# A change to a kernel

A Trainium2 kernel in raw Bass. Each change is traced through the code before it is run; then its result is given, and at the end why.

## The inputs

The reference program's inputs, by name, type and shape:

~~~text
x: float32 [16, 128, 1024]
ctx_4096: float32 [16, 128, 1024]
g_xattn: float32 [1]
g_ffn: float32 [1]
L0_xattn_weight: float32 [128, 128, 3]
L0_ffn_gate_w: float32 [1024, 8]
L0_ffn_up_w: float32 [1024, 2048]
L0_ffn_down_w: float32 [2048, 1024]
L0_ffn_fc1_w: float32 [1024, 512]
L0_ffn_fc2_w: float32 [512, 1024]
L0_ffn_expert_w: float32 [512, 512]
L0_ffn_ln_gamma: float32 [1024]
L0_ffn_ln_beta: float32 [1024]
~~~

## The kernel

This version passes the check below. Parts that the changes do not touch are left out, as marked.

~~~python
from contextlib import ExitStack
import concourse.bass as bass
from concourse import mybir
ALU = mybir.AluOpType
ACT = mybir.ActivationFunctionType
AX = mybir.AxisListType
F32 = mybir.dt.float32
F16 = mybir.dt.float16
BF16 = mybir.dt.bfloat16
I32 = mybir.dt.int32
RMAX = bass.bass_isa.ReduceOp.max
RADD = bass.bass_isa.ReduceOp.add
P = 128
# ... lines 14 to 19 left out
WX, WG, WF1, WUP, W2E, WDN = range(6)
LO, HI = 0, 1
def flamingo_block(nc, x, ctx, g_xattn, g_ffn, w_xattn, w_gate, w_up, w_down, w_fc1, w_fc2,
                   w_expert, ln_gamma, ln_beta, out):
    B, C, T = x.shape
    INT = w_up.shape[1]
    LAT = w_fc1.shape[1]
    NE = w_gate.shape[1]
    KB = T // P
    IT = INT // P
    LT = LAT // P
    BB = 4
    NB = B // BB
    TOK = BB * C
    UT = LT + IT
    HALF = T // 2
    G = 3
    NR = 4
    CH = T // 32
    UIN = 16 * G * G
    with ExitStack() as es:
# ... lines 41 to 44 left out
        def sem(name):
            return es.enter_context(nc.semaphore(name))
        pair_dram = nc.dram_tensor("pair_scratch", (UT, P, 2 * KB * P), F16, kind="Internal").ap()
        side_dram = nc.dram_tensor("side_scratch", (B * T + 2,), F32, kind="Internal").ap()
# ... lines 49 to 55 stand in the diff
        w2_raw = sb("w2", [P, LT, T], F32)
        w2 = w2_raw[:, :, :].bitcast(F16).rearrange("p l (s h) -> p l s h", s=2)
        gate = sb("gate", [P, KB, 2 * NE], F16)
        wx = sb("wx", [P, G, 2, P], F16)
        xT_f = sb("xT", [P, KB * TOK], F32)
# ... lines 61 to 68 left out
        lgb = sb("lgb", [P, LT * TOK + 2 * T], F32)
# ... lines 70 to 72 left out
        bet = lgb[:, LT * TOK + T:]
# ... lines 74 to 77 left out
        home = sb("home", [P, BB, T], F32)
# ... lines 79 to 81 left out
        hi_tmp = work[:, 1, :].bitcast(F16).rearrange("p (b h) -> p b h", b=2)
        y = sb("y", [P, T], F32)
        scr_a = sb("scr", [P, T], F32)
        sides_a = sb("sides", [P, T + 2], F32)
        side_a = sb("sim_side", [P, T + 2], F32)
        squares = [y[:, :].bitcast(BF16), sides_a[:, 0:T].bitcast(BF16)]
# ... lines 88 to 91 left out
        scr = [scr_a[:, :], spare[3][:, 0:T]]
# ... lines 93 to 97 left out
        sim_self = [ring_f[:, 3, :], bet]
# ... lines 99 to 110 left out
        amx = sb("amx", [P, 8], F32)
        fro = sb("fro", [P, LT + IT], F32)
        amr = sb("amr", [P, 8], F32)
        wexp = sb("wexp", [P, 8], I32)
        wsc = sb("wsc", [P, 8], F32)
# ... lines 116 to 122 left out
        LX, L1, LY = range(3)
# ... lines 124 to 141 left out
        dnraw_in = [sem(f"dnraw_in{k}") for k in range(IT)]
# ... lines 143 to 149 left out
        ring_in = [sem(f"ring_in{k}") for k in range(NR)]
        stg_out = [sem(f"stg_out{k}") for k in range(NR)]
# ... lines 152 to 154 left out
        amax_rdy, amax_all = sem("amax_rdy"), sem("amax_all")
        scale_rdy = sem("scale_rdy")
# ... lines 157 to 159 left out
        eT_done, eT_rdy = sem("eT_done"), sem("eT_rdy")
        w2_done, w2_out, w2_rdy = sem("w2_done"), sem("w2_out"), sem("w2_rdy")
# ... lines 162 to 168 stand in the diff
        pads_rdy = sem("pads_rdy")
        sums_done, s0_rdy, nrm_rdy, simo_rdy = sem("sums_done"), sem("s0_rdy"), sem("nrm_rdy"), sem("simo_rdy")
        var_rdy = [sem(f"var_rdy{k}") for k in range(3)]
# ... lines 172 to 178 stand in the diff
        relu_rdy, sq_hid, h_hi, h_rdy = sem("relu_rdy"), sem("sq_hid"), sem("h_hi"), sem("h_rdy")
        l_hi, l_rdy = sem("l_hi"), sem("l_rdy")
        gate_done, rw_rdy = sem("gate_done"), sem("rw_rdy")
        s_done, r_done, s_evac, r_evac = sem("s_done"), sem("r_done"), sem("s_evac"), sem("r_evac")
# ... lines 183 to 202 stand in the diff
            def ahead(value):
                return value if isinstance(value, int) else sp.snap(sp.to_reg(value))
# ... lines 205 to 220 left out
            def unfold_into(j):
                for g in range(G):
                    for k in range(G):
                        p0 = (k - P * g) % G
                        c0 = (P * g + p0) // G
                        num = (P - p0 + G - 1) // G
                        sp.dma_start(U[j % 2][p0:p0 + G * (num - 1) + 1:G, g, :, :],
                                     fp[j][c0:c0 + num, :, k:k + T]).then_inc(u_in[j % 2], 16)
            def sims_into(q, b):
                side = side_dram[bass.ds(q * T + 1, T + 1)].rearrange("(a t) -> a t", a=1)
                same = self_dram[bass.ds(q * T, T)].rearrange("(a t) -> a t", a=1)
                sp.dma_start(sim_side[b][:, 0:T + 1], side.broadcast_to([P, T + 1])).then_inc(sim_in[b], 16)
                sp.dma_start(sim_self[b], same.broadcast_to([P, T])).then_inc(sim_in[b], 16)
            def phase_a_loads(m, j):
# ... lines 235 to 237 left out
                rows, combined, hidden = ahead(32 * (m + 1)), ahead(q), ahead(IT * m)
                sp.wait_ge(f_rdy, f_count)
                sp.wait_ge(pads_rdy, pad_count)
                if j > 0:
                    sp.wait_ge(p_done, used)
                else:
                    sp.wait_ge(up_done, used)
# ... lines 245 to 251 stand in the diff
                if 1 <= j < BB - 1:
                    sp.wait_ge(home_rdy, BB * m + j)
                    load_x(m, j + 1, (j + 1) % 2)
            def first_unfold(j):
                sp.wait_ge(f_rdy, j + 1)
                sp.wait_ge(pads_rdy, 1)
                if j >= 2:
                    sp.wait_ge(p_done, 2 * (j - 1))
# ... lines 260 to 262 left out
            def first_sims(j):
                b = j % 2
# ... lines 265 to 271 stand in the diff
                sims_into(j, b)
            def up_half(n, phase_a, first=False):
                m = n + 1
                for t in range(UT):
                    if t == 0:
                        sp.wait_ge(p_done, 2 * BB * m)
                    if t == G:
                        sp.wait_ge(rs_rdy[L1], BB * m)
                    if t >= NR:
                        sp.wait_ge(up_done, UT * n + t - NR + 1)
                    if first and t < LT:
                        sp.wait_ge(fc1_out[t], 16)
                    elif first:
# ... lines 285 to 295 stand in the diff
                            load_ctx(m, 0)
                            sp.wait_ge(home_rdy, BB * m - 1)
                            load_x(m, 0, 0)
                            if not first:
# ... lines 300 to 311 stand in the diff
            sp.dma_start(g_col[:, 1:2], g_ffn.rearrange("(a b) -> a b", a=1).broadcast_to([P, 1]))\
                .then_inc(g_in, 16)
# ... lines 314 to 330 left out
            first_sims(0)
            first_sims(1)
# ... lines 333 to 345 stand in the diff
                up_half(n, True)
                for j in range(BB):
                    phase_a_loads(n + 1, j)
            up_half(NB - 1, False)
            sp.wait_ge(out_done, 16 * B)
        @block.gpsimd
        def _(pool):
            def products(m, j):
                q = BB * m + j
                pool.wait_ge(ctx_in, 16 * (q - BB + 1))
                if j > 0:
                    pool.wait_ge(prod_used, 2 * q - 1)
                else:
                    pool.wait_ge(u_in[0], UIN * (q - 2))
                pool.tensor_tensor(sides_a[:, 0:T - 1], scr[0][:, 0:T - 1], scr[0][:, 1:T], ALU.mult)
                pool.memset(sides_a[:, T - 1:T], 0.0)
                pool.drain().then_inc(prod1, 1)
                pool.tensor_tensor(scr[0], scr[0], scr[0], ALU.mult).then_inc(prod0, 1)
# ... lines 364 to 366 left out
            def pads(m):
                pool.wait_ge(part_rdy, m + 1)
                pad(0)
                pool.drain().then_inc(pads_rdy, 1)
            def finish(n, j):
# ... lines 372 to 374 left out
                pool.tensor_tensor(y[:, :], y[:, :], home[:, j, :], ALU.add)
                pool.drain().then_inc(y_fin, 1)
            def keep(m, j):
# ... lines 378 to 388 stand in the diff
            pool.memset(fold[:, :], 0.0)
# ... lines 390 to 403 left out
            for j in range(BB):
# ... lines 405 to 410 left out
                if j == 2:
                    pool.wait_ge(amax_rdy, 1)
                    pool.partition_all_reduce(amr[:, WX:WG + 1], amx[:, WX:WG + 1], P, RMAX)\
# ... lines 414 to 446 stand in the diff
                    if phase_a:
                        keep(n + 1, j)
            up_half(0, first=True)
            down_half(0, True)
            with pool.Fori(1, NB - 1) as n:
                up_half(n)
# ... lines 453 to 455 left out
        def _(act):
            def std(k, q):
                act.wait_ge(var_rdy[k], q + 1)
# ... lines 459 to 462 left out
            def f_pairs(m, j):
# ... lines 464 to 466 left out
                act.wait_ge(rs_rdy[LX], q + 1)
# ... lines 468 to 476 left out
                act.activation(scr[b], x_buf[j] if first else work[:, j % 2, :], ACT.Identity,
                               bias=rs[:, LX, 1:2] if not first else rs_x[:, 1, j:j + 1],
                               scale=rs[:, LX, 0:1] if not first else rs_x[:, 0, j:j + 1])
                act.drain()
                act.activation(fp[j if first else 0][:, 0, 1:T + 1], scr[b], ACT.Copy).then_inc(f_hi, 1)
            def x1_normal(m, j):
                first = isinstance(m, int) and m == 0
                q = BB * m + j
                act.wait_ge(rs_rdy[L1], q + 1)
                act.activation(scr[j % 2 if first else 0], x_buf[j] if first else work[:, j % 2, :],
                               ACT.Identity, bias=rs[:, L1, 1:2], scale=rs[:, L1, 0:1]).then_inc(xn_rdy, 1)
            def xt_his(m, j, h):
                bank = psM[:, :] if isinstance(m, int) and m == 0 else psP[:, h, :]
                act.wait_ge(tr_done, 2 * (BB * m + j) + h + 1)
                act.activation(xT[:, 4 * h:4 * h + 4, 0, P * j:P * j + P],
                               bank.rearrange("p (k t) -> p k t", k=4), ACT.Copy).then_inc(xt_hi, 1)
            def finish(n, j):
                q = BB * n + j
                std(LY, q)
                act.wait_ge(rs_rdy[LY], q + 1)
                act.activation(y[:, :], y[:, :], ACT.Identity, bias=rs[:, LY, 1:2],
                               scale=rs[:, LY, 0:1]).then_inc(y_nrm, 1)
# ... lines 499 to 501 left out
            def take_s(n, j, phase_a):
                act.wait_ge(s_done, BB * n + j + 1)
                if not (isinstance(n, int) and BB * n + j == 0):
                    act.wait_ge(out_done, 16 * (BB * n + j))
                act.activation(y[:, :], psS[:, :], ACT.Copy, scale=c_s).then_inc(s_evac, 1)
            def up_half(n, phase_a, first=False):
                m = n + 1
                for t in range(UT):
                    if first and t < NR:
                        for it in range(NR * t, NR * t + NR):
                            tile_hi(it)
                            if it > 0:
                                tile_out(it - 1)
                        if t == NR - 1:
                            tile_out(IT - 1)
                    if first and t == LT + 8:
                        for k in range(NR):
                            act.wait_ge(stg_out[k], 16 * (IT // NR))
                    act.wait_ge(up_done, UT * n + t + 1)
                    bank = up_bank[t % NR]
                    if t < LT:
                        act.activation(lat[:, t, 0, :], bank, ACT.Copy, scale=2.0 ** LAT_SHIFT)\
                            .then_inc(l_hi, 1)
                    else:
                        i = IT * n + t - LT
                        buf = hbuf[:, t % 2, :]
                        if t >= LT + 2:
                            act.wait_ge(h_rdy, i - 1)
                        act.activation(buf, bank, ACT.Relu, scale=2.0 ** HID_SHIFT).then_inc(relu_rdy, 1)
                        act.wait_ge(sq_hid, i + 1)
                        act.activation(hT[:, t - LT, 0, :], buf, ACT.Copy).then_inc(h_hi, 1)
                    if phase_a and t == SUMS_T + 1:
# ... lines 534 to 561 stand in the diff
                    act.wait_ge(stg_out[it % NR], 16 * (it // NR))
                act.activation(staging[:, it % NR, 0, :, :], up_raw[:, :, P * it:P * it + P], ACT.Copy,
                               scale=wsc[:, WUP:WUP + 1]).then_inc(stg_hi, 1)
            def tile_out(it):
                act.wait_ge(stg_rdy, it + 1)
                act.dma_start(pair_dram[LT + it], staging[:, it % NR].rearrange("p s k i -> p (s k i)"))\
                    .then_inc(stg_out[it % NR], 16)
            def down_half(n, phase_a):
# ... lines 570 to 585 left out
            def load_up(k):
                act.dma_start(up_raw[:, k, :], w_up[k * P:(k + 1) * P, :]).then_inc(upraw_in[k], 16)
            def up_squares(k):
                n = UP_ORDER.index(k)
                act.wait_ge(upraw_in[k], 16)
                if n >= 2:
                    act.wait_ge(sq_used, n - 1)
                elif n == 1:
                    act.wait_ge(u_in[0], UIN)
                act.activation(squares[n % 2], up_raw[:, k, :], ACT.Square).then_inc(sq_rdy, 1)
            def w2_evac(l):
                act.wait_ge(w2_done, l + 1)
                if l == 2:
# ... lines 599 to 604 stand in the diff
                act.wait_ge(prod1, j + 1)
                act.activation(ctx_first[:, j, :], ctx_first[:, j, :], ACT.Square).then_inc(prod0, 1)
                if j == 0:
                    act.wait_ge(var_rdy[LX], BB)
                    act.activation(sd_x[:, 1, :], sd_x[:, 0, :], ACT.Sqrt).then_inc(std_rdy[LX], BB)
                f_pairs(0, j)
                if j == 1:
                    for k in range(LT):
                        act.wait_ge(eT_done, k + 1)
                        act.activation(ET[:, k, :], up_bank[k], ACT.Copy).then_inc(eT_rdy, 1)
                if j == 2:
                    act.wait_ge(scale_rdy, 1)
                    act.wait_ge(wxT_done, 1)
                    act.activation(wx[:, :, 0, :], psM[:, 0:G * P].rearrange("p (g o) -> p g o", g=G), ACT.Copy,
                                   scale=wsc[:, WX:WX + 1]).then_inc(wx_hi, 1)
                    act.activation(gate[:, :, 0:NE], gate_raw, ACT.Copy, scale=wsc[:, WG:WG + 1])\
                        .then_inc(gate_hi, 1)
# ... lines 622 to 628 stand in the diff
            norms(0)
            act.wait_ge(scale_rdy, 2)
            act.wait_ge(part_rdy, 1)
            for t in range(LT):
                act.activation(fc1_staging[:, t, 0], fc1_raw[:, :, P * t:P * t + P], ACT.Copy,
                               scale=wsc[:, WF1:WF1 + 1]).then_inc(fc1_hi, 1)
            for t in range(LT):
# ... lines 636 to 644 stand in the diff
                std(L1, j)
                x1_normal(0, j)
# ... lines 647 to 662 stand in the diff
                act.wait_ge(u_in[b], 2 * UIN)
            act.wait_ge(home_rdy, BB)
            up_half(0, True, first=True)
            down_half(0, True)
            with act.Fori(1, NB - 1) as n:
                up_half(n, True)
                down_half(n, True)
            up_half(NB - 1, False)
            down_half(NB - 1, False)
        @block.vector
        def _(dve):
            def stats(k, src, mvk, sdk):
# ... lines 675 to 679 left out
                dve.tensor_scalar(sdk[:, 0:1], mvk[:, 1:2], LN_EPS, None, ALU.add).then_inc(var_rdy[k], 1)
            def scale_bias(k, q, scale, mvk, sdk, rsk):
# ... lines 682 to 693 left out
                dve.drain().then_inc(rs_rdy[k], 1)
# ... lines 695 to 697 left out
            def sum_products(m, j, which):
                first = isinstance(m, int) and m == 0
                q = BB * m + j
                if which == 1:
                    dve.wait_ge(prod1, q + 1)
                    if j == 0 and not (isinstance(m, int) and m <= 1):
                        dve.wait_ge(out_done, 16 * BB * (m - 1))
                    src = prod_first[j % 2] if first else sides_a[:, 0:T]
                else:
                    dve.wait_ge(prod0, q + 1)
                    src = ctx_first[:, j, :] if first else scr[0]
                dve.transpose(y[:, :], src).then_inc(prod_used, 1)
                dve.drain()
                dve.tensor_reduce(part[:, which, CH * j:CH * j + CH],
                                  y[:, :].rearrange("p (c a) -> p c a", a=32), AX.X, ALU.add)
                if which == 0 and j == BB - 1:
                    dve.drain().then_inc(part_rdy, 1)
                else:
                    dve.drain()
# ... lines 717 to 742 left out
            def f_los(m, j):
                first = isinstance(m, int) and m == 0
                f, pair = (scr[j % 2], fp[j]) if first else (scr[0], fp[0])
# ... lines 746 to 748 left out
            def combine(m, j):
# ... lines 750 to 757 left out
                for h in range(2):
                    t0 = HALF * h
                    dve.wait_ge(p_done, 2 * q + h + 1)
                    xh = xr[:, t0:t0 + HALF]
                    left, right = scr[b][:, 0:HALF], scr[b][:, HALF:T]
                    same = sim_self[b][:, t0:t0 + HALF]
                    dve.scalar_tensor_tensor(out=left, in0=psP[:, 0, :], scalar=c_x,
                                             in1=sim_side[b][:, t0:t0 + HALF], op0=ALU.mult, op1=ALU.mult)
                    dve.scalar_tensor_tensor(out=same, in0=psP[:, 1, :], scalar=c_x, in1=same,
                                             op0=ALU.mult, op1=ALU.mult)
                    dve.scalar_tensor_tensor(out=right, in0=psP[:, 2, :], scalar=c_x,
# ... lines 769 to 781 stand in the diff
                normalise(LX, BB * m + j, work[:, j % 2, :], 2.0 ** LOG_ACT)
            def x_stats_first():
                for j in range(BB):
                    dve.wait_ge(x_in[j] if j < 2 else x_tail_in[j - 2], 16)
                    for h in range(2):
                        dve.bn_stats(st_x[:, j, h, :], x_buf[j][:, HALF * h:HALF * h + HALF])
# ... lines 788 to 793 left out
                dve.drain().then_inc(var_rdy[LX], BB)
# ... lines 795 to 808 left out
                dve.drain().then_inc(rs_rdy[LX], BB)
            def xt_los(m, j, halves=(0, 1)):
                for h in halves:
                    bank = psM[:, :] if isinstance(m, int) and m == 0 else psP[:, h, :]
                    dve.wait_ge(xt_hi, 2 * (BB * m + j) + h + 1)
                    dst = xT[:, 4 * h:4 * h + 4, :, P * j:P * j + P]
                    dve.tensor_tensor(dst[:, :, 1, :], bank.rearrange("p (k t) -> p k t", k=4),
                                      dst[:, :, 0, :], ALU.subtract).then_inc(xt_rdy, 1)
# ... lines 817 to 825 left out
            def take_r(n, j):
# ... lines 827 to 829 left out
                dve.scalar_tensor_tensor(out=y[:, :], in0=psR[:, :], scalar=rw[:, j:j + 1], in1=y[:, :],
                                         op0=ALU.mult, op1=ALU.add).then_inc(r_evac, 1)
# ... lines 832 to 834 left out
            def routing(n):
# ... lines 836 to 839 left out
                dve.tensor_tensor(lg[:, :, :], lg[:, :, :], lgp[:, :, 1, :], ALU.add)
# ... lines 841 to 844 left out
                dve.tensor_tensor(rw[:, :], top[:, :, 0], top[:, :, 1], ALU.add)
# ... lines 846 to 857 stand in the diff
                                         scalar=wsc[:, WUP:WUP + 1], in1=staging[:, it % NR, 0, :, :],
                                         op0=ALU.mult, op1=ALU.subtract).then_inc(stg_rdy, 1)
            def norm_scale(k, c0, c1, turn):
                dve.tensor_reduce(amx[:, k:k + 1], fro[:, c0:c1], AX.X, ALU.add)
                dve.drain().then_inc(amax_rdy, 1)
                dve.wait_ge(amax_all, turn)
                pow2(k, k + 1, amr[:, k:k + 1], 2.0 ** -24, 63.5)
            def up_half(n, phase_a, first=False):
                m = n + 1
                for t in range(UT):
                    bank = up_bank[t % NR]
                    if first and t < NR:
                        for it in range(NR * t, NR * t + NR):
                            tile_lo(it)
                    if t < LT:
                        dve.wait_ge(l_hi, LT * n + t + 1)
                        dve.scalar_tensor_tensor(out=lat[:, t, 1, :], in0=bank, scalar=2.0 ** LAT_SHIFT,
                                                 in1=lat[:, t, 0, :], op0=ALU.mult, op1=ALU.subtract)\
                            .then_inc(up_evac, 1)
                    else:
                        i = IT * n + t - LT
                        dve.wait_ge(relu_rdy, i + 1)
                        dve.scalar_tensor_tensor(out=hbuf[:, t % 2, :], in0=bank, scalar=0.0,
# ... lines 881 to 890 stand in the diff
                                          ALU.subtract).then_inc(h_rdy, 1)
                    if phase_a and t == SUMS_T + 1:
                        cosines(m)
                    if phase_a and t == LNX_T:
                        x_stats(m, 0)
                    if first and t == SCALE_T:
                        dve.wait_ge(dn_sq, IT)
                        norm_scale(WDN, LT, LT + IT, 4)
                        dve.tensor_scalar(coef[:, 4:5], wp[:, WUP:WUP + 1], wp[:, WUP:WUP + 1],
                                          wp[:, WDN:WDN + 1], ALU.mult, ALU.mult)
# ... lines 901 to 909 stand in the diff
                for j in range(BB):
                    if phase_a:
# ... lines 912 to 914 left out
                    if phase_a:
# ... lines 916 to 923 left out
            for j in range(BB):
                sum_products(0, j, 1)
                if j == 0:
# ... lines 927 to 929 left out
                    dve.drain().then_inc(amax_rdy, 1)
                sum_products(0, j, 0)
                if j == 1:
                    dve.wait_ge(amax_all, 1)
                    pow2(WX, WG + 1, amr[:, WX:WG + 1], 2.0 ** -23, 0.0)
                    dve.drain().then_inc(scale_rdy, 1)
# ... lines 936 to 940 left out
            dve.scalar_tensor_tensor(out=wx[:, :, 1, :], in0=psM[:, 0:G * P].rearrange("p (g o) -> p g o", g=G),
                                     scalar=wsc[:, WX:WX + 1], in1=wx[:, :, 0, :], op0=ALU.mult,
                                     op1=ALU.subtract).then_inc(wx_rdy, 1)
# ... lines 944 to 948 left out
            dve.wait_ge(amax_all, 2)
            pow2(WF1, WF1 + 1, amr[:, WF1:WF1 + 1], 2.0 ** -24, 63.5)
            dve.drain().then_inc(scale_rdy, 1)
            for t in range(LT):
                dve.wait_ge(fc1_hi, t + 1)
                dve.scalar_tensor_tensor(out=fc1_staging[:, t, 1], in0=fc1_raw[:, :, P * t:P * t + P],
                                         scalar=wsc[:, WF1:WF1 + 1], in1=fc1_staging[:, t, 0],
                                         op0=ALU.mult, op1=ALU.subtract).then_inc(fc1_rdy, 1)
# ... lines 957 to 965 left out
            dve.drain().then_inc(scale_rdy, 1)
            xt_los(0, BB - 1)
            dve.wait_ge(w2_sq, LT)
# ... lines 969 to 973 left out
            dve.drain().then_inc(scale_rdy, 1)
# ... lines 975 to 982 left out
        def _(pe):
# ... lines 984 to 990 left out
            def xattn(m, j, h):
# ... lines 992 to 994 left out
                if h == 1:
                    pe.wait_ge(comb, 2 * q + 1)
                elif first:
                    pe.wait_ge(u_in[b], UIN * (j // 2 + 1))
                    if j > 0:
                        pe.wait_ge(comb, 2 * j)
# ... lines 1001 to 1008 left out
                mm.then_inc(p_done, 1)
# ... lines 1010 to 1026 left out
            def up_half(n, phase_a):
                m = n + 1
                pe.wait_ge(xt_rdy, 2 * BB * m)
                for t in range(UT):
                    pe.wait_ge(ring_in[t % NR], 16 * (n * (UT // NR) + t // NR + 1))
                    if t >= NR:
                        pe.wait_ge(up_evac, UT * n + t - NR + 1)
                    elif not (isinstance(n, int) and n == 0):
                        pe.wait_ge(s_evac if t < 2 else r_evac, BB * n)
                    for k in range(KB):
                        for a, b in ((0, 0), (0, 1), (1, 0)):
                            mm = pe.matmul(up_bank[t % NR], ring[:, t % NR, a, k, :], xT[:, k, b, :],
                                           start=(k == 0 and a == 0 and b == 0),
                                           stop=(k == KB - 1 and a == 1))
                    mm.then_inc(up_done, 1)
                    if phase_a and t == SUMS_T:
                        if not (isinstance(n, int) and n == 0):
                            pe.wait_ge(rw_rdy, n)
                        quadrant_sums(m)
                if phase_a:
                    pe.wait_ge(simo_rdy, m + 1)
                for j in range(BB):
                    c0 = 128 + 2 * NE * j
                    for k in range(KB):
                        pe.matmul(psM[:, c0:c0 + 2 * NE], xT[:, k, 0, P * j:P * j + P], gate[:, k, :],
                                  start=(k == 0), stop=False, skip_group_check=True)
# ... lines 1053 to 1060 stand in the diff
                                           dn[:, i, b, HALF * h:HALF * h + HALF],
                                           start=(i == 0 and a == 0 and b == HI),
                                           stop=(i == IT - 1 and a == 1))
                return mm
            def routed(j):
                for l in range(LT):
                    for a, b in ((0, HI), (0, LO), (1, HI)):
                        for h in range(2):
                            mm = pe.matmul(psR[:, HALF * h:HALF * h + HALF], lat[:, l, a, P * j:P * j + P],
                                           w2[:, l, b, HALF * h:HALF * h + HALF],
                                           start=(l == 0 and a == 0 and b == HI),
                                           stop=(l == LT - 1 and a == 1))
                return mm
            def down_half(n, phase_a, first=False):
                m = n + 1
                for j in range(BB):
                    q = BB * n + j
                    if j == 0:
# ... lines 1079 to 1094 stand in the diff
                    if phase_a:
                        turn(m, j)
# ... lines 1097 to 1118 left out
            def column_norms(k):
                n = UP_ORDER.index(k)
                pe.wait_ge(sq_rdy, n + 1)
                if n == 0:
                    pe.wait_ge(w2_out, LT)
                for b in range(4):
                    mm = pe.matmul(up_bank[b], ones_b[:, :], squares[n % 2][:, 512 * b:512 * b + 512],
                                   start=(n == 0), stop=(n == KB - 1), skip_group_check=True)
                mm.then_inc(sq_used, 1)
# ... lines 1128 to 1135 left out
            for j in range(BB):
                for k in UP_SQ[j]:
                    column_norms(k)
                if j < BB - 1:
                    xattn(0, j + 1, 0)
# ... lines 1141 to 1146 stand in the diff
            up_half(0, True)
            down_half(0, True, first=True)
            with pe.Fori(1, NB - 1) as n:
                up_half(n, True)
                down_half(n, True)
            up_half(NB - 1, False)
# ... lines 1153 to 1170 left out
~~~

## The check

Each version is built for the chip and then run in the instruction-level simulator with its race detector on. The run must end, and the outputs must be finite and agree with the reference within bounds. A version can fail by a data race, a semaphore race, a deadlock, NaN or inf, wrong values, a read of memory that it has not written, or a refusal by the build. The simulator fills memory that was never written with NaN and refuses most reads of bytes that still belong to an earlier tile. The race detector takes semaphore waits and drains, with what follows from them, as order. Queue order serves between TensorE's matmuls and transposes, except in the row-tile case below; on another engine it does not order a compute instruction's write after an earlier compute instruction's read, whatever the distance. It also counts as data races, when nothing orders them, two engines on one PSUM bank and 32-partition quadrant, reads included; two matmuls from different row tiles of one tiling mode into one bank and quadrant; and two Pool instructions in which different Q7 cores both read or both write the same 16 partitions, the cores being counted from each operand's start partition. A wait on an engine's compute instruction covers its earlier compute instructions. Most reads of SBUF or PSUM bytes last written under another tensor's name are refused, padding included.

## Change 1, to the kernel above

~~~diff
--- before.py
+++ after.py
@@ -49,7 +49,6 @@
         self_dram = nc.dram_tensor("self_scratch", (B * T,), F32, kind="Internal").ap()
         big = sb("big", [P, IT * T], F32)
         up_raw = big[:, :].rearrange("p (k i) -> p k i", k=KB)
-        dn_raw = big[:, :].rearrange("p (c h) -> p c h", c=IT)
         dn = big[:, :].bitcast(F16).rearrange("p (c s h) -> p c s h", c=IT, s=2)
         fc2_raw = big[:, 0:LT * T].rearrange("p (m h) -> p m h", m=LT)
         fc1_raw = big[:, (KB - 2) * INT:].rearrange("p (k l) -> p k l", k=KB)
@@ -162,7 +161,9 @@
         fc1_hi, fc1_rdy, w2_sq, dn_sq = sem("fc1_hi"), sem("fc1_rdy"), sem("w2_sq"), sem("dn_sq")
         sq_rdy, sq_used, norms_read = sem("sq_rdy"), sem("sq_used"), sem("norms_read")
         stg_hi, stg_rdy = sem("stg_hi"), sem("stg_rdy")
-        pair_hi, pair_lo, pair_rdy = sem("pair_hi"), sem("pair_lo"), sem("pair_rdy")
+        w2_hi, w2_lo = sem("w2_hi"), sem("w2_lo")
+        dn_hi = sem("dn_hi")
+        dn_rdy = [sem(f"dn_rdy{k}") for k in range(2)]
         prod1, prod0 = sem("prod1"), sem("prod0")
         prod_used = sem("prod_used")
         part_rdy = sem("part_rdy")
@@ -172,7 +173,7 @@
         std_rdy = [sem(f"std_rdy{k}") for k in range(3)]
         rs_rdy = [sem(f"rs_rdy{k}") for k in range(3)]
         f_hi, f_rdy = sem("f_hi"), sem("f_rdy")
-        p_done, comb = sem("p_done"), sem("comb")
+        p_done, comb, left_sum = sem("p_done"), sem("comb"), sem("left_sum")
         xn_rdy, tr_done, xt_hi, xt_rdy = sem("xn_rdy"), sem("tr_done"), sem("xt_hi"), sem("xt_rdy")
         home_rdy = sem("home_rdy")
         up_done, up_evac = sem("up_done"), sem("up_evac")
@@ -183,20 +184,23 @@
         y_nrm, y_fin = sem("y_nrm"), sem("y_fin")
         SIM_T = 2
         UP_ORDER = [2, 3, 4, 5, 6, 7, 0, 1]
-        UP_SQ = ((), (2, 3, 4), (5, 6, 7), (0, 1))
+        UP_SQ = ((), (3,), (5, 6), (0, 1))
+        UP_SQ_MID = ((2,), (4,), (7,), ())
         SUMS_T = 16
         LNX_T = 18
-        DN_ORDER = list(range(0, IT, 2)) + list(range(1, IT, 2))
-        DLOAD_T, DSQ_T = NR, 6
-        PAIRS_AT = {4: (0, 2), 5: (2, 4), 14: (4, 6), 15: (6, 8), 16: (8, 11), 17: (11, 14),
-                    18: (14, 17), 19: (17, 20)}
-        SCALE_T = 14
+        W2_SPLIT = {4: (0, 2), 5: (2, 4)}
+        DN_LOAD = {4: (0, 2), 5: (2, 5), 6: (5, 8), 7: (8, 11), 8: (11, 14), 9: (14, 16)}
+        DN_SQUARE = {t + 2: c for t, c in DN_LOAD.items()}
+        SCALE_T = 12
+        DN_SPLIT = {13: (0, 2), 14: (2, 4), 15: (4, 6), 16: (6, 9), 17: (9, 12), 18: (12, 14), 19: (14, 16)}
+        SIM_STEP = 3
         S_CUTS = (9, 12)
-        def pair_chunk(c):
-            if c < LT:
-                return w2_raw[:, c, :], w2[:, c], W2E
-            d = DN_ORDER[c - LT]
-            return dn_raw[:, d, :], dn[:, d], WDN
+        def sim_tile(first, j):
+            return NR + SIM_STEP * j if first else SIM_T + 4 * j
+        def dn_raw(c):
+            if c < IT - 2:
+                return big[:, (c + 2) * T:(c + 3) * T]
+            return lgb[:, LT * TOK + (c - IT + 2) * T:LT * TOK + (c - IT + 3) * T]
         block = es.enter_context(nc.Block())
         @block.sync
         def _(sp):
@@ -245,7 +249,7 @@
                 unfold_into(0)
                 sp.wait_ge(simrow_out, rows)
                 if j > 0:
-                    sp.wait_ge(rs_rdy[L1], combined)
+                    sp.wait_ge(var_rdy[L1], combined)
                 else:
                     sp.wait_ge(h_rdy, hidden)
                 sims_into(q, 0)
@@ -265,7 +269,7 @@
                 sp.wait_ge(simrow_out, 32)
                 sp.wait_ge(edge_out, 16)
                 if j >= 2:
-                    sp.wait_ge(rs_rdy[L1], j - 1)
+                    sp.wait_ge(var_rdy[L1], j - 1)
                 if j == 0:
                     sp.wait_ge(wxT_done, 1)
                     sp.wait_ge(gate_w_rdy, 1)
@@ -285,11 +289,6 @@
                         sp.wait_ge(stg_out[t % NR], 16 * ((t - LT) // NR + 1))
                     sp.dma_start(ring_f[:, t % NR, :].bitcast(F16), pair_dram[t])\
                         .then_inc(ring_in[t % NR], 16)
-                    if first and DLOAD_T <= t < DLOAD_T + IT // 2:
-                        for c in DN_ORDER[2 * (t - DLOAD_T):2 * (t - DLOAD_T) + 2]:
-                            sp.wait_ge(stg_rdy, IT // 2 if c % 2 == 0 else IT)
-                            sp.dma_start(dn_raw[:, c, :], w_down[P * c:P * c + P, :])\
-                                .then_inc(dnraw_in[c], 16)
                     if phase_a:
                         if t == NR - 1:
                             sp.wait_ge(tr_done, 2 * BB * m)
@@ -300,12 +299,12 @@
                                 sp.wait_ge(home_rdy, BB * m)
                                 load_x(m, 1, 1)
                         for j in range(1, BB):
-                            if t == 4 * j + 5:
+                            if t == sim_tile(first, j) + (2 if first else 3):
                                 load_ctx(m, j)
                 if phase_a:
                     store_sims(m)
                     if first:
-                        sp.wait_ge(pair_rdy, LT + IT)
+                        sp.wait_ge(dn_sq, IT)
                         load_x(m, 1, 1)
             sp.dma_start(g_col[:, 0:1], g_xattn.rearrange("(a b) -> a b", a=1).broadcast_to([P, 1]))\
                 .then_inc(g_in, 16)
@@ -333,13 +332,13 @@
             for j in range(2, BB):
                 first_unfold(j)
                 first_sims(j)
-            sp.wait_ge(p_done, 2 * BB)
-            sp.wait_ge(rs_rdy[L1], BB)
+            up_half(0, True, first=True)
+            for k in range(2):
+                sp.wait_ge(dn_rdy[k], IT // 2)
             sp.dma_start(gam, ln_gamma.rearrange("(a h) -> a h", a=1).broadcast_to([P, T]))\
                 .then_inc(gb_in, 16)
             sp.dma_start(bet, ln_beta.rearrange("(a h) -> a h", a=1).broadcast_to([P, T]))\
                 .then_inc(gb_in, 16)
-            up_half(0, True, first=True)
             for j in range(BB):
                 phase_a_loads(1, j)
             with sp.Fori(1, NB - 1) as n:
@@ -378,11 +377,17 @@
                 pool.wait_ge(rs_rdy[L1], BB * m + j + 1)
                 pool.wait_ge(xn_rdy, BB * m + j + 1)
                 pool.tensor_tensor(home[:, j, :], work[:, j % 2, :], bet, ALU.add).then_inc(home_rdy, 1)
-            def move_his(c0, c1):
-                for c in range(c0, c1):
-                    pool.wait_ge(pair_lo, c + 1)
-                    pool.tensor_scalar(pair_chunk(c)[1][:, HI, :], hi_tmp[:, c % 2, :], 1.0, 1.0, ALU.mult,
-                                       ALU.mult).then_inc(pair_rdy, 1)
+            def dn_lo(c):
+                pool.wait_ge(dn_hi, c + 1)
+                pool.tensor_scalar(dn_raw(c), dn_raw(c), wsc[:, WDN:WDN + 1], 1.0, ALU.mult, ALU.mult)
+                pool.drain()
+                pool.tensor_tensor(dn[:, c, LO, :], dn_raw(c), dn[:, c, HI, :], ALU.subtract)\
+                    .then_inc(dn_rdy[1], 1)
+            def move_w2():
+                for l in range(LT):
+                    pool.wait_ge(w2_lo, l + 1)
+                    pool.tensor_scalar(w2[:, l, HI, :], hi_tmp[:, l % 2, :], 1.0, 1.0, ALU.mult,
+                                       ALU.mult).then_inc(w2_rdy, 1)
             pool.memset(zeros[:, :], 0.0)
             pool.memset(ident[:, :], 0.0)
             pool.memset(ones_b[:, :], 1.0)
@@ -414,33 +419,43 @@
                         .then_inc(amax_all, 1)
             pool.wait_ge(amax_rdy, 2)
             pool.partition_all_reduce(amr[:, WF1:WF1 + 1], amx[:, WF1:WF1 + 1], P, RADD).then_inc(amax_all, 1)
-            for j in range(BB):
+            def keep_first(j):
                 if j == 2:
                     pool.wait_ge(w2_done, LT)
                 pool.wait_ge(xn_rdy, j + 1)
                 pool.tensor_scalar(home[:, j, :], x_buf[j], 1.0, 1.0, ALU.mult, ALU.mult)\
                     .then_inc(home_rdy, 1)
+            for j in range(BB):
+                for h in range(2):
+                    pool.wait_ge(comb, 2 * j + h + 1)
+                    left, same = scr[j % 2][:, 0:HALF], sim_self[j % 2][:, HALF * h:HALF * h + HALF]
+                    pool.tensor_tensor(left, left, same, ALU.add).then_inc(left_sum, 1)
+                    if j > 0 and h == 0:
+                        keep_first(j - 1)
+            keep_first(BB - 1)
             pool.wait_ge(amax_rdy, 3)
             pool.partition_all_reduce(amr[:, W2E:W2E + 1], amx[:, W2E:W2E + 1], P, RADD).then_inc(amax_all, 1)
             def up_half(n, first=False):
+                for j in range(BB):
+                    products(n + 1, j)
+                    if first and j == 0:
+                        move_w2()
                 if first:
+                    pool.wait_ge(amax_rdy, 4)
+                    pool.partition_all_reduce(amr[:, WDN:WDN + 1], amx[:, WDN:WDN + 1], P, RADD)\
+                        .then_inc(amax_all, 1)
+                    for c in range(1, 4, 2):
+                        dn_lo(c)
+                pads(n + 1)
+                if first:
+                    for c in range(5, IT, 2):
+                        dn_lo(c)
                     pool.wait_ge(gb_in, 32)
                     pool.tensor_scalar(gam, gam, th[:, 1:2], 1.0, ALU.mult, ALU.mult)
                     pool.tensor_scalar(bet, bet, th[:, 1:2], 1.0, ALU.mult, ALU.mult)
                     pool.drain()
-                for j in range(BB):
-                    products(n + 1, j)
-                    if first and j == 0:
-                        move_his(0, LT)
-                    if first and j <= 1:
-                        for k in range(2 * j, 2 * j + 2):
-                            pool.tensor_tensor(home[:, k, :], home[:, k, :], bet, ALU.add)
-                if first:
-                    pool.wait_ge(amax_rdy, 4)
-                    pool.partition_all_reduce(amr[:, WDN:WDN + 1], amx[:, WDN:WDN + 1], P, RADD)\
-                        .then_inc(amax_all, 1)
-                    move_his(LT, LT + IT)
-                pads(n + 1)
+                    for k in range(BB):
+                        pool.tensor_tensor(home[:, k, :], home[:, k, :], bet, ALU.add)
             def down_half(n, phase_a):
                 for j in range(BB):
                     finish(n, j)
@@ -534,28 +549,32 @@
                         norms(m)
                     if phase_a and t == LNX_T:
                         std(LX, BB * m)
-                    if first and DSQ_T <= t < DSQ_T + IT // 2:
-                        if t == DSQ_T:
-                            act.wait_ge(pair_rdy, LT)
-                        for c in range(2 * (t - DSQ_T), 2 * (t - DSQ_T) + 2):
-                            act.wait_ge(dnraw_in[DN_ORDER[c]], 16)
-                            act.activation(hi_tmp[:, 0, :].bitcast(BF16), dn_raw[:, DN_ORDER[c], :], ACT.Square,
+                    if first:
+                        for c in range(*DN_LOAD.get(t, (0, 0))):
+                            act.dma_start(dn_raw(c), w_down[P * c:P * c + P, :]).then_inc(dnraw_in[c], 16)
+                        for l in range(*W2_SPLIT.get(t, (0, 0))):
+                            w2_split_hi(l)
+                        for c in range(*DN_SQUARE.get(t, (0, 0))):
+                            if c == 0:
+                                act.wait_ge(w2_rdy, LT)
+                            act.wait_ge(dnraw_in[c], 16)
+                            act.activation(hi_tmp[:, 0, :].bitcast(BF16), dn_raw(c), ACT.Square,
                                            accum_out=fro[:, LT + c:LT + c + 1])
                             act.drain().then_inc(dn_sq, 1)
-                    if first and t in PAIRS_AT:
-                        for c in range(*PAIRS_AT[t]):
-                            chunk_hi(c)
-            def chunk_hi(c):
-                raw, _, k = pair_chunk(c)
-                act.wait_ge(scale_rdy, 4 if c < LT else 5)
+                        for c in range(*DN_SPLIT.get(t, (0, 0))):
+                            dn_split_hi(c)
+            def w2_split_hi(l):
+                act.wait_ge(scale_rdy, 4)
+                if l >= 2:
+                    act.wait_ge(w2_rdy, l - 1)
+                act.activation(hi_tmp[:, l % 2, :], w2_raw[:, l, :], ACT.Copy, scale=wsc[:, W2E:W2E + 1])\
+                    .then_inc(w2_hi, 1)
+            def dn_split_hi(c):
+                act.wait_ge(scale_rdy, 5)
                 if c >= 2:
-                    act.wait_ge(pair_rdy, c - 1)
-                else:
-                    act.wait_ge(home_rdy, BB)
-                if c == LT:
-                    act.wait_ge(dn_sq, IT)
-                act.activation(hi_tmp[:, c % 2, :], raw, ACT.Copy, scale=wsc[:, k:k + 1])\
-                    .then_inc(pair_hi, 1)
+                    act.wait_ge(dn_rdy[c % 2], c // 2)
+                act.activation(dn[:, c, HI, :], dn_raw(c), ACT.Copy, scale=wsc[:, WDN:WDN + 1])\
+                    .then_inc(dn_hi, 1)
             def tile_hi(it):
                 act.wait_ge(scale_rdy, 3)
                 if it >= NR:
@@ -599,6 +618,10 @@
                     act.wait_ge(part_rdy, 1)
                 act.activation(w2_raw[:, l, :], (psS if l % 2 == 0 else psR)[:, :], ACT.Copy)\
                     .then_inc(w2_out, 1)
+            def w2_squares(l):
+                act.drain()
+                act.activation(squares[0][:, 0:T], w2_raw[:, l, :], ACT.Square, accum_out=fro[:, l:l + 1])
+                act.drain().then_inc(w2_sq, 1)
             act.wait_ge(g_in, 32)
             act.activation(th[:, :], g_col[:, :], ACT.Tanh).then_inc(tanh_rdy, 1)
             for j in range(BB):
@@ -622,7 +645,7 @@
                     act.wait_ge(f1_in, 16)
                     act.activation(fc1_junk, fc1_raw, ACT.Square, accum_out=amx[:, WF1:WF1 + 1])\
                         .then_inc(amax_rdy, 1)
-            for k in UP_ORDER[0:4]:
+            for k in UP_ORDER[0:2]:
                 load_up(k)
             w2_evac(0)
             w2_evac(1)
@@ -636,9 +659,11 @@
                 act.wait_ge(fc1_rdy, t + 1)
                 act.dma_start(pair_dram[t], fc1_staging[:, t].rearrange("p s k i -> p (s k i)"))\
                     .then_inc(fc1_out[t], 16)
-            for k in UP_ORDER[4:6]:
+            w2_evac(2)
+            for l in range(3):
+                w2_squares(l)
+            for k in UP_ORDER[2:4]:
                 load_up(k)
-            w2_evac(2)
             for j in range(BB):
                 for k in UP_SQ[j]:
                     up_squares(k)
@@ -647,16 +672,19 @@
                 if j == 0:
                     for t in range(LT):
                         act.wait_ge(fc1_out[t], 16)
-                xt_his(0, j, 0)
-                xt_his(0, j, 1)
                 if j == 0:
                     w2_evac(3)
+                    w2_squares(3)
+                xt_his(0, j, 0)
+                if j == 0:
+                    for k in UP_ORDER[4:6]:
+                        load_up(k)
+                for k in UP_SQ_MID[j]:
+                    up_squares(k)
+                xt_his(0, j, 1)
+                if j == 1:
                     for k in UP_ORDER[6:8]:
                         load_up(k)
-                    for l in range(LT):
-                        act.activation(squares[0][:, 0:T], w2_raw[:, l, :], ACT.Square,
-                                       accum_out=fro[:, l:l + 1])
-                        act.drain().then_inc(w2_sq, 1)
             act.wait_ge(tr_done, 2 * BB)
             act.wait_ge(rs_rdy[L1], BB)
             for b in range(2):
@@ -769,13 +797,16 @@
                                              in1=sim_side[b][:, t0 + 1:t0 + HALF + 1], op0=ALU.mult,
                                              op1=ALU.mult)
                     dve.drain().then_inc(comb, 1)
-                    dve.tensor_tensor(left, left, same, ALU.add)
+                    if not first:
+                        dve.tensor_tensor(left, left, same, ALU.add)
                     dve.tensor_tensor(xh, xh, right, ALU.add)
+                    if first and j > 0:
+                        xt_los(0, j - 1, (h,))
                     dve.drain()
+                    if first:
+                        dve.wait_ge(left_sum, 2 * j + h + 1)
                     dve.tensor_tensor(xh, xh, left, ALU.add)
                     dve.drain()
-                    if first and j > 0:
-                        xt_los(0, j - 1, (h,))
                 normalise(L1, q, xr, 2.0 ** LOG_ACT)
             def x_stats(m, j):
                 dve.wait_ge(x_in[j % 2], (2 * m + j // 2) * 16)
@@ -846,12 +877,16 @@
                 dve.drain()
                 dve.tensor_scalar(rw[:, :], rw[:, :], c_r, None, ALU.mult)
                 dve.drain()
-            def chunk_lo(c):
-                raw, pair, k = pair_chunk(c)
-                dve.wait_ge(pair_hi, c + 1)
-                dve.scalar_tensor_tensor(out=pair[:, LO, :], in0=raw, scalar=wsc[:, k:k + 1],
-                                         in1=hi_tmp[:, c % 2, :], op0=ALU.mult, op1=ALU.subtract)\
-                    .then_inc(pair_lo, 1)
+            def w2_split_lo(l):
+                dve.wait_ge(w2_hi, l + 1)
+                dve.scalar_tensor_tensor(out=w2[:, l, LO, :], in0=w2_raw[:, l, :], scalar=wsc[:, W2E:W2E + 1],
+                                         in1=hi_tmp[:, l % 2, :], op0=ALU.mult, op1=ALU.subtract)\
+                    .then_inc(w2_lo, 1)
+            def dn_lo(c):
+                dve.wait_ge(dn_hi, c + 1)
+                dve.scalar_tensor_tensor(out=dn[:, c, LO, :], in0=dn_raw(c), scalar=wsc[:, WDN:WDN + 1],
+                                         in1=dn[:, c, HI, :], op0=ALU.mult, op1=ALU.subtract)\
+                    .then_inc(dn_rdy[0], 1)
             def tile_lo(it):
                 dve.wait_ge(stg_hi, it + 1)
                 dve.scalar_tensor_tensor(out=staging[:, it % NR, 1, :, :], in0=up_raw[:, :, P * it:P * it + P],
@@ -881,10 +916,9 @@
                                                  in1=hbuf[:, t % 2, :], op0=ALU.max, op1=ALU.mult)
                         dve.drain().then_inc(up_evac, 1)
                         dve.drain().then_inc(sq_hid, 1)
-                    if phase_a and t >= SIM_T and (t - SIM_T) % 4 == 0 and (t - SIM_T) // 4 < BB:
-                        sum_products(m, (t - SIM_T) // 4, 1)
-                    if phase_a and t >= SIM_T and (t - SIM_T) % 4 == 1 and (t - SIM_T) // 4 < BB:
-                        sum_products(m, (t - SIM_T) // 4, 0)
+                    for j in range(BB if phase_a else 0):
+                        if t in (sim_tile(first, j), sim_tile(first, j) + 1):
+                            sum_products(m, j, 1 if t == sim_tile(first, j) else 0)
                     if t >= LT:
                         dve.wait_ge(h_hi, i + 1)
                         dve.tensor_tensor(hT[:, t - LT, 1, :], hbuf[:, t % 2, :], hT[:, t - LT, 0, :],
@@ -901,9 +935,12 @@
                         dve.drain()
                         dve.tensor_scalar(c_s, coef[:, 4:5], 2.0 ** -17, None, ALU.mult)
                         dve.drain().then_inc(scale_rdy, 1)
-                    if first and t in PAIRS_AT:
-                        for c in range(*PAIRS_AT[t]):
-                            chunk_lo(c)
+                    if first:
+                        for l in range(*W2_SPLIT.get(t, (0, 0))):
+                            w2_split_lo(l)
+                        for c in range(*DN_SPLIT.get(t, (0, 0))):
+                            if c % 2 == 0:
+                                dn_lo(c)
                 routing(n)
             def down_half(n, phase_a):
                 m = n + 1
@@ -1053,8 +1090,10 @@
                         mm = pe.matmul(psM[:, c0:c0 + NE], xT[:, k, 1, P * j:P * j + P], gate[:, k, 0:NE],
                                        start=False, stop=(k == KB - 1), skip_group_check=True)
                 mm.then_inc(gate_done, 1)
-            def shared(j, i0, i1):
+            def shared(j, i0, i1, first=False):
                 for i in range(i0, i1):
+                    if first:
+                        pe.wait_ge(dn_rdy[i % 2], i // 2 + 1)
                     for a, b in ((0, HI), (0, LO), (1, HI)):
                         for h in range(2):
                             mm = pe.matmul(psS[:, HALF * h:HALF * h + HALF], hT[:, i, a, P * j:P * j + P],
@@ -1079,16 +1118,16 @@
                         pe.wait_ge(up_evac, UT * (n + 1))
                         pe.wait_ge(h_rdy, IT * (n + 1))
                         if first:
-                            pe.wait_ge(pair_rdy, LT + IT)
+                            pe.wait_ge(w2_rdy, LT)
                     else:
                         pe.wait_ge(s_evac, q)
-                    shared(j, 0, S_CUTS[0])
+                    shared(j, 0, S_CUTS[0], first and j == 0)
                     if phase_a:
                         xattn(m, j, 0)
-                    shared(j, *S_CUTS)
+                    shared(j, *S_CUTS, first and j == 0)
                     if phase_a:
                         xattn(m, j, 1)
-                    shared(j, S_CUTS[1], IT).then_inc(s_done, 1)
+                    shared(j, S_CUTS[1], IT, first and j == 0).then_inc(s_done, 1)
                     if j > 0:
                         pe.wait_ge(r_evac, q)
                     routed(j).then_inc(r_done, 1)
@@ -1141,6 +1180,8 @@
                 turn_first(j, 0)
                 if j < BB - 1:
                     xattn(0, j + 1, 1)
+                for k in UP_SQ_MID[j]:
+                    column_norms(k)
                 turn_first(j, 1)
             pe.wait_ge(gate_w_rdy, 1)
             pe.wait_ge(norms_read, 1)
~~~

### Trace

**1. Hunks in order.** Facts only.
- `dn_raw` becomes a function: c<14 is `big[(c+2)T:(c+3)T]`; c=14,15 are the two T-wide tails of `lgb`.
- `pair_*` semaphores go; `w2_hi`, `w2_lo`, `dn_hi`, `dn_rdy[2]`, `left_sum` appear; `w2_rdy` was already declared.
- Schedules: `UP_SQ`/`UP_SQ_MID`, `W2_SPLIT`, `DN_LOAD`, `DN_SQUARE`, `SCALE_T=12`, `DN_SPLIT`, `sim_tile`.
- SP: sims wait `var_rdy[L1]`; w_down loads leave; ctx loads retimed; gam/bet loads come after `up_half(0)`.
- Pool: `dn_lo`, `move_w2`, left sums, `keep_first`; products come before the gam/bet work.
- - ACT: w_down DMAs, W2/dn splits, earlier squares.
- - DVE: left add removed when `first`, `xt_los` moved, `w2_split_lo`, even `dn_lo`.
- PE: per-chunk `dn_rdy` waits, column norms in the middle of a turn.

**2. Sizes.** T=1024 follows from two 512-column halves and from `4*h:4*h+4` giving KB=8. IT=16, INT=2048, LT=4, UT=20. `big` holds 16T columns. Raw 13 ends at 16T, inside. Raw 14 and 15 end at LT*TOK+2T, the exact width of `lgb`.

**3. Do the w_down loads hit live `up_raw`?** At t=3 ACT runs `tile_out(IT - 1)`, which waits `stg_rdy` 16; each increment is DVE `tile_lo` after `stg_hi`, so both engines have finished reading `big`. The DMAs start at t=4. The `lgb` tails load at t=9. `bet` was `sim_self[1]`; ACT waited `rs_rdy[L1]` BB, `tr_done` 8 and `home_rdy` BB before `up_half`. The old SP load had `p_done` 8 and `rs_rdy` 4, both implied here.

**4. Does a converted chunk overwrite an unread raw one?** dn[c] occupies columns cT..(c+1)T, which is raw c-2. For c=2, ACT waits `dn_rdy[0]` ≥ 1, so DVE `dn_lo(0)` is done. c=3 waits `dn_rdy[1]` ≥ 1, Pool's c=1. c=9 waits `dn_rdy[1]` ≥ 4, chunks 1,3,5,7. c=15 waits 7, chunks 1..13. The LO write of chunk c comes after `dn_hi` c+1, which follows that wait. dn[0] and dn[1] land in old `up_raw`, ordered through `stg_rdy` and `dn_hi`. All squares (t=6..11) precede DVE's scale at t=12. The parities hold.

**5. Pool `dn_lo` legality and ordering.** Operands are all SBUF. The scaled raw is fp32, HI is fp16, LO is fp16. The in-place scale waits `dn_hi`, so ACT has read raw; a `pool.drain()` separates the scale from the subtract. LO is disjoint from raw c. The arithmetic equals DVE's form. The Trainium skill page on GPSIMD only bars PSUM and names the shared port, a speed matter.

**6. W2 split through `hi_tmp`.** l=0,1 at t=4; l=2 waits `w2_rdy` 1 and l=3 waits 2. Pool raises `w2_rdy` after `w2_lo`, so DVE has read the slot too. First use of `hi_tmp` follows `home_rdy` BB. Squares into slot 0 wait `w2_rdy` LT. SP's `load_x(m, 1, 1)` waits `dn_sq` 16, later than every `hi_tmp` use. `w2_rdy` has no other user in the printed lines but PE's wait in `down_half`; left-out lines cannot be judged.

**7. Left sums.** DVE drains, increments `comb`; Pool waits 2j+h+1, adds, raises `left_sum`; DVE waits 2j+h+1 before `xh + left`. For j=3,h=1 both are 8. The h=1 rewrite of `left` follows DVE's drained read. SP refills `sim_self` on `var_rdy[L1]` j-1; that increment comes from the stats of combine j-2, after DVE waited for Pool. Closed for both readers.

**8. Does the first phase lock?** PE j=0: xattn(0,1,0), turn_first(0,0), xattn(0,1,1) needing comb 3, then column norm n=0. DVE raises comb 3 before `xt_los(0,0,(0,))`, which needs `xt_hi` 1; ACT gives it right after `w2_evac(3)`. The printed PE loop has no W2 product in it, so `w2_done` 4 comes earlier. ACT then does square n=0, and PE goes on to turn_first(0,1). ACT n=2 needs `sq_used` 1 (j=0 middle); n=4 needs 3 (j=1 middle); n=7 needs 6 (j=2 middle). PE reaches the last after comb 7, which asks nothing of ACT's j=3. Pool keep_first(2) needs xn_rdy 3, given after n=4. No cycle.

**9. `squares[0]` is y.** `w2_squares` runs after `part_rdy` 1, so DVE's transposes are over; each one drains. The fourth comes before up square n=0. Loads of k=6,7 follow `fc1_rdy`; k=0,1 follow `w2_evac(3)`.

**10. Ring slots 0..2** may now load before `rs_rdy[L1]` BB, under `p_done` 8 alone; slot 3, `sim_self[0]`, keeps the t==G wait. Other first-phase aliases of slots 0..2 are left out.

**11. Does the up phase lock?** DVE at t=12 waits `amax_all` 4, which Pool gives only after products(1,3). That needs `ctx_in` 64: SP t=15, `up_done` 12. PE may run to tile 16 since `up_evac` is 13. `prod_used` 13 is met by tiles 10 and 11. Pool then does chunks 1 and 3, and `pads` waits `part_rdy` 2, given by DVE at t=14 without needing chunk 5. ACT c=5 (t=15) needs chunk 3, already before pads; c=7 (t=16) needs 5, after pads. c=8 needs DVE's 6, reached after `h_hi` of t=16, raised earlier by ACT. This resolves without a loop.

**12. Products without the gb wait.** Pool's write of `sides_a` could meet PE's column norm n=7. `ctx_in` 16 comes from a load after `tr_done` 8, behind that norm in PE order. Closed.

**13. gam and bet.** SP waits both `dn_rdy` at 8, so raw 14,15 are spent; Pool waits `gb_in` 32 only after its odd chunks. The scales drain before `home + bet`. `finish(0,0)` reads home afterwards; its first lines are left out, but y must be drained between the gam product and the home add.

**14. PE down half.** `shared` at j=0 waits `dn_rdy[i % 2]` ≥ i//2+1, top value 8. HI is covered through `dn_hi`. xattn(1,0,·) needs SP loads, which wait only on dn_rdy and not on PE's s_done. W2 is covered by `w2_rdy` LT.

**15. Weighing.** No fault was found in the printed lines. The riskiest access is ACT's write of dn[c,HI] over raw c-2, closed by `act.wait_ge(dn_rdy[c % 2], c // 2)`. Remaining doubt lies with ring aliases, hidden `w2_rdy` uses, and the home read in `finish`; if one of these fails, a data race is likeliest. The forecast is a pass.

Verdict before the run: it passes the check (chance of passing: 77 in 100).

### Result

The version passed the check.

## Why change 1 passed

A near version failed with a data race:

~~~text
RaceCondition: Single-core race (core 0)
READ(w2) without proper synchronization with prior op WRITE(w2) which is Activation instruction #43, but this READ is only synchronized with Activation instructions through #41.
Prior Instruction I-1046 : ACT Activation wait:S[w2_done]>=4 out=[dt.float32@w2_set+3072:[[4096, 128], [1, 1024]]] in=[dt.float32@psR_set:[[1024, 128], [1, 1024]], 0, 1, 0] func=ActivationFunctionType.Copy  update:S[w2_out]++1
Current Instruction I-1047 : ACT Activation out=[dt.bfloat16@y_set:[[2048, 128], [1, 1024]], dt.float32@fro_set+3:[[20, 128], [1, 1]]] in=[dt.float32@w2_set+3072:[[4096, 128], [1, 1024]], 0, 1, 0] func=ActivationFunctionType.Square 
~~~

From that version to this one:

~~~diff
--- before.py
+++ after.py
@@ -620,4 +620,5 @@
                     .then_inc(w2_out, 1)
             def w2_squares(l):
+                act.drain()
                 act.activation(squares[0][:, 0:T], w2_raw[:, l, :], ACT.Square, accum_out=fro[:, l:l + 1])
                 act.drain().then_inc(w2_sq, 1)
~~~

The most fragile place is ACT at j == 0, where `w2_evac(3)` is now followed at once by `w2_squares(3)`. The first writes `w2_raw[:, 3, :]` and the second reads it on the same engine. Nothing waits between them, so `act.drain()` at the head of `w2_squares` is the only order.

The near version lacks that drain. Its message names exactly this pair: I-1046, the Copy to `w2_set+3072` with `update:S[w2_out]++1`, and I-1047, the Square of the same bytes into `fro_set+3`. The read is ordered only through Activation #41, while the write is #43. The adjacent slices did not need the new drain. Slices 0 and 1 were written before the `fc1_rdy` waits, and the drain ending the earlier squares covers slice 2.

The earlier kernel had no leading drain either. There the Squares for l = 0, 1 and 2 each ended in `act.drain().then_inc(w2_sq, 1)` between `w2_evac(3)` and the Square of slice 3. The change split that loop and removed this protection.

The deciding rule comes from the check and the message: queue order on ACT does not make a write visible to the next read, but a drain does. The Trainium skill's VectorE page measures stale same-engine reads on trn2, including a ScalarE accumulator output used as the next `scale`. This exact pair on a chip is not run.

The trace in hindsight. The forecast was right, but for `w2_squares` step 9 only looked at `squares[0]` and "each one drains"; it never paired `w2_evac(3)` with the next Square, so the deciding drain went unnamed.

Step 8, "ACT gives it right after `w2_evac(3)`": `w2_squares(3)` stands between. Step 11, "`prod_used` 13 is met by tiles 10 and 11": 8 + 2 + 2 + 1 makes 13 at tile 10 alone. Step 14, "wait only on dn_rdy": `phase_a_loads` also waits on `f_rdy`, `pads_rdy`, `up_done`, `simrow_out` and `h_rdy`. Step 10, "under `p_done` 8 alone": the printed `sp.wait_ge(fc1_out[t], 16)` also stands before the loads of slots 0..2. Step 5, "only bars PSUM and names the shared port": that page also warns that consecutive Pool instructions are no barrier between Q7 cores, which does no harm here, since `dn_lo` has a drain between its two instructions.

Steps 6, 8, 10 and 13 leaned on left-out lines. The pass settles those doubts for the simulator: ring aliases, other `w2_rdy` uses and `finish`.

To carry over. When a loop of same-engine work is split so that a read moves directly behind the write of its slice, check which drain or wait stood between them before, and whether one still does.
